# CIN kernel: head cut from five chunks to four, four-chunk shared tail starting at chunk 4, new chunk order, earlier start with PE warm-up

A Trainium2 kernel in Tile, reviewed for correctness before it was run.

## The reference

~~~python
import numpy as np
import jax
import jax.numpy as jnp
def _softmax(x, axis=-1):
    return jax.nn.softmax(x, axis=axis)
def _gelu(x):
    return jax.nn.gelu(x, approximate=True)
def _silu(x):
    return jax.nn.silu(x)
def _sigmoid(x):
    return jax.nn.sigmoid(x)
def _layernorm(x, axis=-1, eps=1e-5):
    m = jnp.mean(x, axis=axis, keepdims=True)
    v = jnp.var(x, axis=axis, keepdims=True)
    return (x - m) / jnp.sqrt(v + eps)
def _scatter_add(tgt, idx, src, axis=0):
    return tgt.at[idx].add(src)
def _segment_sum(src, seg, n):
    return jax.ops.segment_sum(src, seg, n)
kernel_name = 'mk_rec_standalone_d1_rec_5a0562'
def setup_inputs(seed: int = 0):
    np.random.seed(seed)
    _w = jnp.asarray
    def _rec_inputs():
        import jax
        import jax.numpy as jnp
        _rk = jax.random.key(seed)
        r_x = -0.000520686 + 1.00062 * jax.random.normal(jax.random.fold_in(_rk, 1), (1024, 64, 16), jnp.float32)
        return r_x
    r_x = _rec_inputs()
    def _L0_rec_setup():
        import jax, jax.numpy as jnp
        import numpy as np
        B, F, E = (2048, 64, 16)
        CROSS = [128, 128, 128]
        def _cin_forward(x, Ws, bs, fc_w, fc_b, split_half=True):
            x0 = x
            h = x
            xs = []
            n = len(Ws)
            for i in range(n):
                z = jnp.einsum('bfe,bge->bfge', x0, h)
                Bn, f0, fh, e = z.shape
                z = z.reshape(Bn, f0 * fh, e)
                y = jnp.einsum('oc,bce->boe', Ws[i], z) + bs[i][None, :, None]
                if split_half and i != n - 1:
                    half = y.shape[1] // 2
                    x_i, h = (y[:, :half, :], y[:, half:, :])
                else:
                    x_i, h = (y, y)
                xs.append(x_i)
            pooled = jnp.sum(jnp.concatenate(xs, axis=1), axis=2)
            return pooled @ fc_w.T + fc_b
        key = jax.random.key(seed)
        ks = jax.random.split(key, 16)
        x = jax.random.normal(ks[0], (B, F, E), dtype=jnp.float32)
        prev = F
        ws, bs = ([], [])
        fc_in = 0
        for i, out_ch in enumerate(CROSS):
            in_ch = F * prev
            s = 1.0 / np.sqrt(in_ch)
            ws.append(jax.random.uniform(ks[1 + 2 * i], (out_ch, in_ch), jnp.float32, -s, s))
            bs.append(jax.random.uniform(ks[2 + 2 * i], (out_ch,), jnp.float32, -s, s))
            if i != len(CROSS) - 1:
                out_ch //= 2
            prev = out_ch
            fc_in += prev
        sfc = 1.0 / np.sqrt(fc_in)
        fc_w = jax.random.uniform(ks[10], (1, fc_in), jnp.float32, -sfc, sfc)
        fc_b = jax.random.uniform(ks[11], (1,), jnp.float32, -sfc, sfc)
        return {'x': x, 'W0': ws[0], 'b0': bs[0], 'W1': ws[1], 'b1': bs[1], 'W2': ws[2], 'b2': bs[2], 'fc_w': fc_w, 'fc_b': fc_b}
    _L0_rec_all = _L0_rec_setup()
    _L0_rec_in = {k: v for k, v in _L0_rec_all.items() if k in ('W0', 'b0', 'W1', 'b1', 'W2', 'b2', 'fc_w', 'fc_b', )}
    del _L0_rec_all
    return {
        "r_x": r_x,
        "L0_rec_W0": _L0_rec_in["W0"],
        "L0_rec_b0": _L0_rec_in["b0"],
        "L0_rec_W1": _L0_rec_in["W1"],
        "L0_rec_b1": _L0_rec_in["b1"],
        "L0_rec_W2": _L0_rec_in["W2"],
        "L0_rec_b2": _L0_rec_in["b2"],
        "L0_rec_fc_w": _L0_rec_in["fc_w"],
        "L0_rec_fc_b": _L0_rec_in["fc_b"],
    }
def reference(r_x, L0_rec_W0, L0_rec_b0, L0_rec_W1, L0_rec_b1, L0_rec_W2, L0_rec_b2, L0_rec_fc_w, L0_rec_fc_b):
    import jax
    import jax.numpy as jnp
    def _L0_rec_ref(x, W0, b0, W1, b1, W2, b2, fc_w, fc_b):
        import jax, jax.numpy as jnp
        import numpy as np
        B, F, E = (2048, 64, 16)
        CROSS = [128, 128, 128]
        def _cin_forward(x, Ws, bs, fc_w, fc_b, split_half=True):
            x0 = x
            h = x
            xs = []
            n = len(Ws)
            for i in range(n):
                z = jnp.einsum('bfe,bge->bfge', x0, h)
                Bn, f0, fh, e = z.shape
                z = z.reshape(Bn, f0 * fh, e)
                y = jnp.einsum('oc,bce->boe', Ws[i], z) + bs[i][None, :, None]
                if split_half and i != n - 1:
                    half = y.shape[1] // 2
                    x_i, h = (y[:, :half, :], y[:, half:, :])
                else:
                    x_i, h = (y, y)
                xs.append(x_i)
            pooled = jnp.sum(jnp.concatenate(xs, axis=1), axis=2)
            return pooled @ fc_w.T + fc_b
        return _cin_forward(x, [W0, W1, W2], [b0, b1, b2], fc_w, fc_b)
    y = _L0_rec_ref(r_x, L0_rec_W0, L0_rec_b0, L0_rec_W1, L0_rec_b1, L0_rec_W2, L0_rec_b2, L0_rec_fc_w, L0_rec_fc_b)
    return y
~~~

## The kernel before

This version passed the check below.

~~~python
from contextlib import ExitStack
import concourse.bass as bass
import concourse.tile as tile
from concourse import mybir
from concourse._compat import with_exitstack
F32 = mybir.dt.float32
AF = mybir.ActivationFunctionType
ALU = mybir.AluOpType
AX = mybir.AxisListType
F = 64
E = 16
B = 1024
CB = 32
N = CB * E
NCH = B // CB
NI = 4
NJ = 4
NT = NI * NJ
XR = 128 + NI
EXT = 96
HEAD = [4, 5, 6, 0, 1]
NF = len(HEAD)
KEPT = HEAD[-2:]
NV = 200
FIRST = 8
SQ = slice(96, 128)
@with_exitstack
def cin_kernel(ctx, tc, xra, xrb, xh, wh, w0r, w1h, w2t, wx1, wx0, vec, out):
    nc = tc.nc
    ctx.enter_context(tc.manual_schedule())
    const = ctx.enter_context(tc.tile_pool(name="const", bufs=1))
    setup = ctx.enter_context(tc.tile_pool(name="setup", bufs=1))
    xp = ctx.enter_context(tc.tile_pool(name="xp", bufs=3))
    zp = ctx.enter_context(tc.tile_pool(name="zp", bufs=12))
    sp = ctx.enter_context(tc.tile_pool(name="sp", bufs=2))
    ps = ctx.enter_context(tc.tile_pool(name="ps", bufs=2, space=bass.MemoryType.PSUM))
    dr = ctx.enter_context(tc.tile_pool(name="dr", bufs=1, space=bass.MemoryType.DRAM))
    halves = [slice(0, F), slice(F, 128)]
    def const_tile(name, shape):
        return const.tile(shape, F32, tag=name, name=name)
    def z_tile(name):
        return zp.tile([128, NI, N], F32, tag="z", name=name)
    def flat_tile(name):
        return z_tile(name).rearrange("p i n -> p (i n)")
    def set_tile(name):
        return setup.tile([128, NI * N], F32, tag="set", name=name)
    vs = const_tile("vs", [128, NV])
    nc.scalar.dma_start(out=vs, in_=vec)
    fc2, bh1, bh2 = vs[:, 0:1], vs[:, 1:2], vs[0:64, 2:3]
    bcol, fcol, fcb = vs[:, 3:5], vs[:, 5:7], vs[0:2, 7:8]
    w0ds, fcr = vs[:, 8:72], vs[:, 72:200]
    fv2 = const_tile("fv2", [128, 32])
    nc.scalar.copy(fv2, fc2.to_broadcast([128, 32]))
    pick = const_tile("pick", [128, 4])
    nc.gpsimd.memset(pick, 0.0)
    for k in range(4):
        nc.gpsimd.memset(pick[32 * k : 32 * k + 1, k : k + 1], 1.0)
    ones = const_tile("ones", [128, 2])
    nc.gpsimd.memset(ones, 0.0)
    nc.gpsimd.memset(ones[0:64, 0:1], 1.0)
    nc.gpsimd.memset(ones[64:128, 1:2], 1.0)
    w_all = const_tile("w_all", [128, NT + 1, 192])
    w_sq = const_tile("w_sq", [128, 192])
    v1w = const_tile("v1w", [128, F])
    bd = const_tile("bd", [128, 128])
    nc.gpsimd.memset(w_all[:, NT, :], 0.0)
    nc.gpsimd.memset(bd, 0.0)
    xas, xbs, zls, xxs = {}, {}, {}, {}
    def load_xa(c, at=slice(0, NI)):
        if c not in xas or at.start == 0:
            xas[c] = xp.tile([128, NI, N], F32, tag="xa", name=f"xa_{c}")
        nc.sync.dma_start(
            out=xas[c][:, at, :],
            in_=bass.AP(
                tensor=xra.tensor, offset=c * XR * N + at.start * N,
                ap=[[N, 128], [1, (at.stop - at.start) * N]],
            ),
        )
    def load_chunk(c):
        load_xa(c)
        xb = xp.tile([128, NJ, N], F32, tag="xb", name=f"xb_{c}")
        nc.sync.dma_start(out=xb, in_=xrb[c])
        xbs[c] = [xb[:, j, :] for j in range(NJ)]
    c0, c1, c2, c3, c4 = HEAD
    xb0 = z_tile("xb0")
    w0t = z_tile("w0t")
    w2s = [flat_tile(f"w2_{k}") for k in range(2)]
    w1s = set_tile("w1s")
    load_xa(c0, slice(0, 2))
    nc.sync.dma_start(out=xb0[:, 0, :], in_=xh)
    load_xa(c0, slice(2, 4))
    nc.sync.dma_start(out=w0t[:, 0, :], in_=wh)
    nc.sync.dma_start(out=xb0[:, 1:NJ, :], in_=xrb[c0][:, 1:NJ, :])
    nc.sync.dma_start(out=w0t[:, 1:NJ, :], in_=w0r)
    xbs[c0] = [xb0[:, j, :] for j in range(NJ)]
    w0s = [w0t[:, j, :].rearrange("p (i v g) -> p i v g", v=2, g=F) for j in range(NJ)]
    load_chunk(c1)
    for k in range(2):
        nc.sync.dma_start(out=w2s[k], in_=w2t[k])
    load_chunk(c2)
    nc.sync.dma_start(out=w1s, in_=w1h)
    acc = const_tile("acc", [128, 2, NCH // 2, CB])
    hb = const_tile("hb", [128, NF, N // 2])
    accs, uus, zs, ys = {}, {}, {}, {}
    def new_acc(c, n=N):
        accs[c] = ps.tile([128, n], F32, tag="acc", name=f"acc_{c}", bufs=4)
    def product(c, j, pieces=1):
        zs[c, j] = z_tile(f"z_{c}_{j}")
        n = NI // pieces
        for i in range(0, NI, n):
            nc.vector.tensor_tensor(
                zs[c, j][:, i : i + n, :], xas[c][:, i : i + n, :],
                xbs[c][j].unsqueeze(1).to_broadcast([128, n, N]), ALU.mult,
            )
        if j == NJ - 1:
            nc.scalar.activation(zs[c, j][SQ, 0, :], xas[c][SQ, 0, :], AF.Square)
    def squares(c):
        zls[c] = xp.tile([128, N], F32, tag="zl", name=f"zl_{c}", bufs=4)
        nc.scalar.activation(zls[c][0:64], xas[c][0:64, 0, :], AF.Square)
    def last_tile(c):
        if c < FIRST:
            squares(c)
            nc.scalar.copy(zls[c][64:128], xas[c][64:128, 0, :])
        else:
            if c % 4 == 0:
                zls[c // 4] = xp.tile([128, N], F32, tag="zl", name=f"sq_{c}", bufs=4)
            at = 32 * (c % 4)
            nc.scalar.activation(zls[c // 4][at : at + 32], xas[c][0:32, 0, :], AF.Square)
        if c % 2 == 0:
            xxs[c // 2] = sp.tile([128, N], F32, tag="xx", name=f"xx_{c}", bufs=4)
        to = halves[c % 2]
        nc.scalar.copy(xxs[c // 2][to], xas[c][to, 0, :])
    def w_cols(c):
        return slice(64, 192) if c >= FIRST and c % 2 else slice(0, 128)
    def contract(c, j):
        for i in range(NI):
            t = j * NI + i
            nc.tensor.matmul(
                accs[c], w_all[:, t, w_cols(c)], zs[c, j][:, i, :],
                start=(t == 0 and (c < FIRST or c % 4 < 2)),
                stop=(t == NT - 1 and c >= FIRST and c % 4 >= 2),
            )
    def contract_last(c):
        nc.tensor.matmul(accs[c], w_all[:, NT, 0:128], zls[c], start=False, stop=True)
    def contract_shared(first):
        for r in range(4):
            c, at = first + r, slice(32 * r, 32 * r + 32)
            nc.tensor.matmul(
                accs[c], w_sq[at, w_cols(c)], zls[first // 4][at], start=(r >= 2), stop=(r < 2),
                tile_position=(32 * r, 0),
            )
        for k in (first // 2, first // 2 + 1):
            ys[k] = ps.tile([128, N], F32, tag="y", name=f"y_{k}")
            for n in range(2):
                c, rows, q = 2 * k + n, halves[n], halves[1 - n]
                nc.tensor.matmul(
                    accs[c][q], v1w[rows], xxs[k][rows], start=False, stop=(c % 4 < 2),
                    skip_group_check=True,
                )
            for rows in halves:
                nc.tensor.matmul(ys[k][rows], bd[rows, rows], xxs[k][rows], start=True, stop=True)
    H2 = N // 2
    def half_contract(c, part, j):
        cols = slice(part * F, (part + 1) * F)
        rows = slice(0, F) if part == 0 and j == NJ else slice(0, 128)
        for t in (NT,) if j == NJ else range(j * NI, (j + 1) * NI):
            z = zls[c] if t == NT else zs[c, j][:, t % NI, :]
            for n in range(2):
                nc.tensor.matmul(
                    accs[c][halves[n]], w_all[rows, t, cols], z[rows, n * H2 : (n + 1) * H2],
                    start=(t == 0), stop=(t == NT),
                )
    def keep_h1(c):
        nc.scalar.activation(hb[:, HEAD.index(c), :], accs[c], AF.Identity, bias=bh1)
    def uu_tile(k):
        if k not in uus:
            uus[k] = sp.tile([128, 2, N], F32, tag="uu", name=f"uu_{k}")
        return uus[k]
    def factors(c):
        uu = uu_tile(c // 2)[halves[c % 2], 0, :]
        if c in HEAD:
            for n in range(2):
                at = halves[n]
                nc.vector.tensor_tensor(
                    uu[:, n * H2 : (n + 1) * H2], accs[c][at], hb[at, HEAD.index(c), :], ALU.mult
                )
            return
        h = halves[c % 2 if c >= FIRST else 0]
        q = sp.tile([128, N], F32, tag="q", name=f"q_{c}")
        nc.scalar.copy(q[h], accs[c][64 - h.start : 128 - h.start])
        nc.vector.scalar_tensor_tensor(uu, accs[c][h], bh1[h], q[h], ALU.add, ALU.mult)
    def v0x(k):
        ys[k] = ps.tile([128, N], F32, tag="y", name=f"y_{k}")
        nc.tensor.matmul(ys[k], bd, xxs[k], start=True, stop=True)
    def x_v0x(k):
        nc.vector.scalar_tensor_tensor(uu_tile(k)[:, 1, :], ys[k], cx, xxs[k], ALU.add, ALU.mult)
    def sums(k, rows=slice(0, 128), parts=slice(0, 2)):
        nc.vector.tensor_reduce(
            acc[rows, parts, k, :],
            uus[k][rows, parts].rearrange("p k (b e) -> p k b e", e=E),
            AX.X,
            ALU.add,
        )
    def h1_weights(j):
        nc.vector.tensor_tensor(
            w_all[:, j * NI : (j + 1) * NI, 0:64], w0s[j][:, :, 0, :], w0s[j][:, :, 1, :], ALU.add
        )
    new_acc(c0, H2)
    squares(c0)
    for j in range(NJ):
        product(c0, j, 2 if j == 0 else 1)
        if j == NJ - 1:
            nc.vector.memset(w0s[j][SQ, 0, 1, :], 0.0)
        h1_weights(j)
    nc.vector.tensor_copy(w_all[0:32, NT, 0:64], w0ds[0:32])
    for j in range(NJ + 1):
        half_contract(c0, 0, j)
    keep_h1(c0)
    squares(c1)
    load_chunk(c3)
    v2r = flat_tile("v2r")[:, 0:1024].rearrange("p (n c) -> p n c", n=2)
    v2t = const_tile("v2t", [128, F])
    for n in range(2):
        pv = ps.tile([128, 512], F32, tag="set", name=f"pv2_{n}")
        for k in range(4):
            nc.tensor.matmul(
                pv[32 * k : 32 * k + 32], fv2, w2s[n][:, k * 512 : (k + 1) * 512],
                start=True, stop=True,
                tile_position=(0, 32 * k),
            )
        nc.scalar.copy(v2r[:, n, :], pv)
    new_acc(c1, H2)
    for j in range(NJ - 1):
        product(c1, j)
    for j in range(2):
        half_contract(c1, 0, j)
    pt = ps.tile([128, F // 4, 4], F32, tag="acc", name="pt", bufs=4)
    v2q = v2r.rearrange("p n (s o) -> p (n s) o", o=F)
    for q in range(F // 4):
        for to in halves:
            nc.tensor.matmul(pt[to, q, :], v2q[:, q, :], pick, start=True, stop=True)
    nc.scalar.copy(v2t, pt.rearrange("p q k -> p (q k)"))
    product(c1, NJ - 1)
    half_contract(c1, 0, 2)
    load_chunk(c4)
    m_sb = z_tile("m_sb")
    pms = [ps.tile([128, N], F32, tag=("set", "y")[m // 2], name=f"pm_{m}") for m in range(NI)]
    for m in (0, 1):
        for n in range(2):
            for h in range(2):
                nc.tensor.matmul(
                    pms[m + 2 * n][halves[h ^ n]], v2t[halves[h]],
                    w1s[halves[h], (m + 2 * n) * N : (m + 2 * n + 1) * N], start=True, stop=True,
                )
    for m in range(NI):
        nc.scalar.copy(m_sb[:, m, :], pms[m])
    for j in range(3, NJ + 1):
        half_contract(c1, 0, j)
    md = dr.tile([EXT, EXT, F], F32, tag="md", name="md")
    row = EXT * F
    def m_ap(f1, f2, dims):
        return bass.AP(tensor=md.tensor, offset=md.offset + f1 * row + f2 * F, ap=dims)
    m_rows = m_sb.rearrange("p m c -> p (m c)")
    for half, queue in enumerate((nc.sync, nc.scalar)):
        queue.dma_start(
            out=m_ap(0, 32 * half, [[row, F], [1, 32 * F]]), in_=m_rows[halves[half]]
        )
    nc.scalar.dma_start(out=m_ap(64, 32, [[row, 32], [1, 32 * F]]), in_=m_rows[64:96])
    nc.sync.dma_start(out=m_ap(32, 64, [[row, 32], [1, 32 * F]]), in_=m_rows[32:64])
    nc.sync.dma_start(out=m_ap(64, 64, [[row, 32], [1, 4 * F]]), in_=m_rows[0:32, 0 : 4 * F])
    nc.sync.dma_start(
        out=m_ap(64, 68, [[row, 4], [4 * F, 7], [1, 4 * F]]),
        in_=m_rows[0:4, 4 * F :].rearrange("p (k c) -> p k c", c=4 * F),
    )
    keep_h1(c1)
    squares(c2)
    for c in KEPT:
        last_tile(c)
    def head(c):
        new_acc(c, H2)
        for j in range(NJ):
            product(c, j)
        for j in range(NJ + 1):
            half_contract(c, 0, j)
        keep_h1(c)
    head(c2)
    ms = set_tile("ms").rearrange("p (v t g) -> p v t g", v=2, g=F)
    def skewed(f1, f2, dims):
        at = len(dims) - 2
        return m_ap(f1, f2, dims[:at] + [[row + F, F]] + dims[at:])
    for half in range(2):
        (nc.sync, nc.scalar)[half].dma_start(
            out=ms[halves[half], 0].rearrange("p (j i) g -> p j (i g)", i=NI),
            in_=skewed(16 * half + 4, 0, [[4 * row, NJ], [1, NI * F]]),
        )
    for i in range(NI):
        for half in range(2):
            queue = nc.scalar if half and i < 2 else nc.sync
            queue.dma_start(
                out=ms[halves[half], 1].rearrange("p (j i) g -> p j i g", i=NI)[:, :, i, :],
                in_=skewed(i, 16 * half + 4, [[4 * F, NJ], [1, F]]),
            )
    dg = const_tile("dg", [128, F])
    nc.sync.dma_start(out=dg[SQ], in_=m_ap(32, 32, [[row + F, 32], [1, F]]))
    nc.sync.dma_start(out=w_sq[:, 64:128], in_=m_ap(0, 0, [[0, 4], [row + F, 32], [1, F]]))
    head(c3)
    new_acc(c4, H2)
    for j in range(NJ - 1):
        product(c4, j)
        half_contract(c4, 0, j)
    nc.vector.tensor_tensor(w_all[:, 0:NT, 64:128], ms[:, 0], ms[:, 1], ALU.add)
    nc.vector.tensor_copy(w_all[SQ, (NJ - 1) * NI, 64:128], dg[SQ])
    nc.vector.tensor_copy(w_all[0:32, NT, 64:128], w_sq[0:32, 64:128])
    product(c4, NJ - 1)
    load_chunk(2)
    w1x = flat_tile("w1x")
    nc.sync.dma_start(out=w1x, in_=wx1)
    new_acc(c3, H2)
    for j in range(NJ):
        half_contract(c3, 1, j)
    for j in range(NJ - 1, NJ + 1):
        half_contract(c4, 0, j)
    keep_h1(c4)
    new_acc(c4, H2)
    for j in range(NJ):
        half_contract(c4, 1, j)
    def weigh(w, fc, out):
        nk, n = out.shape[-1], fc.shape[-1]
        w = w.rearrange("p (k c) -> p k c", c=n)
        nc.vector.tensor_tensor(w, w, fc.unsqueeze(1).to_broadcast([128, nk, n]), ALU.mult)
        nc.vector.tensor_reduce(out, w, AX.X, ALU.add)
    last_tile(2)
    for j in range(NJ):
        product(2, j)
    v1h = const_tile("v1h", [128, 32])
    weigh(w1x, fcr[:, 64:128], v1h)
    for to in halves:
        for n in range(2):
            nc.vector.tensor_copy(v1w[to, 32 * n : 32 * n + 32], v1h[halves[n]])
    nc.scalar.copy(w_all[64:128, NT, 64:128], v1w[64:128])
    nc.scalar.copy(w_all[:, 0:NT, 128:192], w_all[:, 0:NT, 0:64])
    for to in (slice(0, 64), slice(128, 192)):
        nc.scalar.copy(w_sq[:, to], w0ds)
    load_chunk(3)
    w0x = flat_tile("w0x")
    nc.sync.dma_start(out=w0x, in_=wx0)
    cx = const_tile("cx", [128, 1])
    pcx = ps.tile([128, 1], F32, tag="set", name="pcx")
    for to in halves:
        nc.tensor.matmul(pcx[to], v2t[0:64], bh2, start=True, stop=True)
    nc.scalar.copy(cx, pcx)
    cst = const_tile("cst", [2, 1])
    pc = ps.tile([2, 1], F32, tag="set", name="pc")
    for j in range(2):
        nc.tensor.matmul(
            pc, fcol[:, j : j + 1].to_broadcast([128, 2]), bcol[:, j : j + 1],
            start=(j == 0), stop=(j == 1),
        )
    nc.scalar.activation(cst, pc, AF.Identity, bias=fcb, scale=float(E))
    last_tile(3)
    for j in range(NJ):
        product(3, j)
    v0h = const_tile("v0h", [128, 32])
    weigh(w0x, fcr[:, 0:64], v0h)
    for to in halves:
        for n in range(2):
            nc.vector.tensor_copy(bd[to, to.start + 32 * n : to.start + 32 * n + 32], v0h[halves[n]])
    NP = NCH // 2
    po = ps.tile([2, NP, CB], F32, tag="set", name="po")
    res = const_tile("res", [2, NP, CB])
    outs = out.rearrange("(k h b) o -> h k (b o)", h=2, b=CB)
    def pool(pairs, part):
        nc.tensor.matmul(
            po[:, pairs, :], ones, acc[:, part, pairs, :],
            start=(part == 1), stop=(part == 0), skip_group_check=True,
        )
    def finish(pairs):
        nc.scalar.activation(res[:, pairs, :], po[:, pairs, :], AF.Identity, bias=cst)
        nc.scalar.dma_start(out=outs[:, pairs, :], in_=res[:, pairs, :])
    order = list(range(2, NCH))
    first, last = slice(0, NP - 1), slice(NP - 1, NP)
    for s, c in enumerate(order):
        k, shared = c // 2, c >= FIRST
        if s + 2 < len(order):
            ahead = order[s + 2]
            load_chunk(ahead)
            last_tile(ahead)
            for j in range(NJ):
                product(ahead, j)
        if not shared or c % 4 < 2:
            new_acc(c, H2 if c in HEAD else N)
        for j in range(NJ):
            if j == 2:
                if s == 0:
                    for n in KEPT:
                        half_contract(n, 1, NJ)
                if s == 1:
                    v0x(0)
                if c % 2 and not shared:
                    v0x(k)
                if s == len(order) - 1:
                    pool(first, 1)
                    pool(first, 0)
            if c in HEAD:
                half_contract(c, 1, j)
            else:
                contract(c, j)
        if c in HEAD:
            half_contract(c, 1, NJ)
        elif not shared:
            contract_last(c)
        elif c % 4 == 1:
            for n in (1, 2):
                new_acc(c + n)
            contract_shared(c - 1)
        if s == len(order) - 1:
            finish(first)
        if s == 0:
            for n in KEPT:
                factors(n)
        elif not shared or c % 4 in (0, 3):
            factors(order[s - 1])
        elif c % 4 == 2:
            factors(c - 2)
            factors(c - 1)
            x_v0x(k - 1)
            x_v0x(k)
        if s == 1:
            x_v0x(0)
            sums(0)
        if c % 2 and not shared:
            x_v0x(k)
        elif s and c % 2 == 0:
            sums(k - 1)
    sums(NP - 1, parts=slice(1, 2))
    sums(NP - 1, slice(0, 64), slice(0, 1))
    pool(last, 1)
    factors(NCH - 1)
    sums(NP - 1, slice(64, 128), slice(0, 1))
    pool(last, 0)
    finish(last)
def kernel(r_x, L0_rec_W0, L0_rec_b0, L0_rec_W1, L0_rec_b1, L0_rec_W2, L0_rec_b2, L0_rec_fc_w, L0_rec_fc_b):
    import numpy as np
    import concourse.bacc as bacc
    from concourse.bass_utils import run_bass_kernel_spmd as run
    p = np.arange(128)[:, None]
    t = np.arange(NT)[None, :]
    f = (p % F + t % NI) % F
    g = (p % F + 16 * (p // F) + 4 * (t // NI + 1)) % F
    x = np.asarray(r_x).reshape(NCH, CB, F, E).transpose(0, 2, 1, 3).reshape(NCH, F, N)
    xra = x[:, np.arange(XR) % F]
    xrb = x[:, g[:, ::NI]]
    w0 = np.asarray(L0_rec_W0).reshape(128, F, F)
    w1 = np.asarray(L0_rec_W1).reshape(128, F, F)
    w2 = np.asarray(L0_rec_W2).reshape(128, F, F)
    w0p = np.stack([w0[64:, f, g], w0[64:, g, f]]).transpose(2, 3, 0, 1)
    d = np.arange(32)
    w0p[SQ, NT - NI, 0] = w0[64:, 32 + d, 32 + d].T
    w0p = w0p.reshape(128, NJ, N)
    w1q = w1[64:].reshape(64, 2, 2, 16 * F)
    w1q = np.stack([w1q[:, :, 0], w1q[:, ::-1, 1]], axis=2).transpose(1, 0, 2, 3).reshape(128, 32 * F)
    b0, b1, b2 = (np.asarray(b) for b in (L0_rec_b0, L0_rec_b1, L0_rec_b2))
    fc = np.asarray(L0_rec_fc_w)[0]
    vec = np.concatenate([
        np.stack([
            fc[128:], np.tile(b0[64:], 2), np.tile(b1[64:], 2), np.concatenate([b0[:64], b1[:64]]),
            b2, fc[:128], fc[128:], np.full(128, np.asarray(L0_rec_fc_b)[0]),
        ], axis=1),
        np.tile(w0[64:, d, d].T, (4, 1)),
        np.tile(fc[:128], (128, 1)),
    ], axis=1)
    def summed(w):
        return w.reshape(w.shape[0], F, 2, 32).transpose(2, 1, 3, 0).reshape(128, -1)
    ins = {
        "xra": xra,
        "xrb": xrb,
        "xh": xrb[HEAD[0], :, 0],
        "wh": w0p[:, 0],
        "w0r": w0p[:, 1:],
        "w1h": w1q,
        "w2t": w2.reshape(128, 2, 8, 4, F).transpose(1, 0, 3, 2, 4).reshape(2, 128, 32 * F),
        "wx1": summed(w1[:64]),
        "wx0": summed(w0[:64]),
        "vec": vec,
    }
    nc = bacc.Bacc("TRN2", target_bir_lowering=False, num_devices=1)
    arrays, args = {}, []
    for name, a in ins.items():
        a = np.ascontiguousarray(a)
        arrays[f"in_{name}"] = a
        args.append(nc.dram_tensor(f"in_{name}", a.shape, mybir.dt.from_np(a.dtype), kind="ExternalInput").ap())
    o = nc.dram_tensor("out_0", (B, 1), F32, kind="ExternalOutput").ap()
    with tile.TileContext(nc) as tc:
        cin_kernel(tc, *args, o)
    r = run(nc, [arrays], core_ids=[0])
    return r.results[0]["out_0"]
~~~

## The change

The head now handles chunks 2, 3, 0 and 1, and every other chunk goes through the shared path that contracts the square terms of four chunks together, so the separate `contract_last` path disappears. Chunks 4 to 7 run first in the main loop, then 2 and 3 finish their second half, then 8 to 31. Start-up is shortened by loading one slice of chunk 2 first, splitting its first product, building the first weights earlier, and running twelve zero matmuls to warm the PE. The second operand of `ms` is loaded evenly from the SP and ACT queues.

~~~diff
--- before.py
+++ after.py
@@ -17,13 +17,13 @@
 NJ = 4
 NT = NI * NJ
 XR = 128 + NI
 EXT = 96
-HEAD = [4, 5, 6, 0, 1]
+HEAD = [2, 3, 0, 1]
 NF = len(HEAD)
 KEPT = HEAD[-2:]
 NV = 200
-FIRST = 8
+FIRST = 4
 SQ = slice(96, 128)
 @with_exitstack
 def cin_kernel(ctx, tc, xra, xrb, xh, wh, w0r, w1h, w2t, wx1, wx0, vec, out):
     nc = tc.nc
@@ -64,9 +64,12 @@
     v1w = const_tile("v1w", [128, F])
     bd = const_tile("bd", [128, 128])
     nc.gpsimd.memset(w_all[:, NT, :], 0.0)
     nc.gpsimd.memset(bd, 0.0)
-    xas, xbs, zls, xxs = {}, {}, {}, {}
+    pw = ps.tile([128, 128], F32, tag="y", name="pw")
+    for k in range(12):
+        nc.tensor.matmul(pw, bd, bd, start=True, stop=True)
+    xas, xbs, zls, xxs, sqs = {}, {}, {}, {}, {}
     def load_xa(c, at=slice(0, NI)):
         if c not in xas or at.start == 0:
             xas[c] = xp.tile([128, NI, N], F32, tag="xa", name=f"xa_{c}")
         nc.sync.dma_start(
@@ -80,17 +83,18 @@
         load_xa(c)
         xb = xp.tile([128, NJ, N], F32, tag="xb", name=f"xb_{c}")
         nc.sync.dma_start(out=xb, in_=xrb[c])
         xbs[c] = [xb[:, j, :] for j in range(NJ)]
-    c0, c1, c2, c3, c4 = HEAD
+    c0, c1, c2, c3 = HEAD
     xb0 = z_tile("xb0")
     w0t = z_tile("w0t")
     w2s = [flat_tile(f"w2_{k}") for k in range(2)]
     w1s = set_tile("w1s")
-    load_xa(c0, slice(0, 2))
+    load_xa(c0, slice(0, 1))
     nc.sync.dma_start(out=xb0[:, 0, :], in_=xh)
+    nc.sync.dma_start(out=w0t[:, 0, :], in_=wh)
+    load_xa(c0, slice(1, 2))
     load_xa(c0, slice(2, 4))
-    nc.sync.dma_start(out=w0t[:, 0, :], in_=wh)
     nc.sync.dma_start(out=xb0[:, 1:NJ, :], in_=xrb[c0][:, 1:NJ, :])
     nc.sync.dma_start(out=w0t[:, 1:NJ, :], in_=w0r)
     xbs[c0] = [xb0[:, j, :] for j in range(NJ)]
     w0s = [w0t[:, j, :].rearrange("p (i v g) -> p i v g", v=2, g=F) for j in range(NJ)]
@@ -103,16 +107,16 @@
     hb = const_tile("hb", [128, NF, N // 2])
     accs, uus, zs, ys = {}, {}, {}, {}
     def new_acc(c, n=N):
         accs[c] = ps.tile([128, n], F32, tag="acc", name=f"acc_{c}", bufs=4)
-    def product(c, j, pieces=1):
-        zs[c, j] = z_tile(f"z_{c}_{j}")
-        n = NI // pieces
-        for i in range(0, NI, n):
-            nc.vector.tensor_tensor(
-                zs[c, j][:, i : i + n, :], xas[c][:, i : i + n, :],
-                xbs[c][j].unsqueeze(1).to_broadcast([128, n, N]), ALU.mult,
-            )
+    def product(c, j, first=0, last=NI):
+        if first == 0:
+            zs[c, j] = z_tile(f"z_{c}_{j}")
+        at = slice(first, last)
+        nc.vector.tensor_tensor(
+            zs[c, j][:, at, :], xas[c][:, at, :],
+            xbs[c][j].unsqueeze(1).to_broadcast([128, last - first, N]), ALU.mult,
+        )
         if j == NJ - 1:
             nc.scalar.activation(zs[c, j][SQ, 0, :], xas[c][SQ, 0, :], AF.Square)
     def squares(c):
         zls[c] = xp.tile([128, N], F32, tag="zl", name=f"zl_{c}", bufs=4)
@@ -122,11 +126,11 @@
             squares(c)
             nc.scalar.copy(zls[c][64:128], xas[c][64:128, 0, :])
         else:
             if c % 4 == 0:
-                zls[c // 4] = xp.tile([128, N], F32, tag="zl", name=f"sq_{c}", bufs=4)
+                sqs[c // 4] = xp.tile([128, N], F32, tag="zl", name=f"sq_{c}", bufs=4)
             at = 32 * (c % 4)
-            nc.scalar.activation(zls[c // 4][at : at + 32], xas[c][0:32, 0, :], AF.Square)
+            nc.scalar.activation(sqs[c // 4][at : at + 32], xas[c][0:32, 0, :], AF.Square)
         if c % 2 == 0:
             xxs[c // 2] = sp.tile([128, N], F32, tag="xx", name=f"xx_{c}", bufs=4)
         to = halves[c % 2]
         nc.scalar.copy(xxs[c // 2][to], xas[c][to, 0, :])
@@ -136,18 +140,15 @@
         for i in range(NI):
             t = j * NI + i
             nc.tensor.matmul(
                 accs[c], w_all[:, t, w_cols(c)], zs[c, j][:, i, :],
-                start=(t == 0 and (c < FIRST or c % 4 < 2)),
-                stop=(t == NT - 1 and c >= FIRST and c % 4 >= 2),
+                start=(t == 0 and c % 4 < 2), stop=(t == NT - 1 and c % 4 >= 2),
             )
-    def contract_last(c):
-        nc.tensor.matmul(accs[c], w_all[:, NT, 0:128], zls[c], start=False, stop=True)
     def contract_shared(first):
         for r in range(4):
             c, at = first + r, slice(32 * r, 32 * r + 32)
             nc.tensor.matmul(
-                accs[c], w_sq[at, w_cols(c)], zls[first // 4][at], start=(r >= 2), stop=(r < 2),
+                accs[c], w_sq[at, w_cols(c)], sqs[first // 4][at], start=(r >= 2), stop=(r < 2),
                 tile_position=(32 * r, 0),
             )
         for k in (first // 2, first // 2 + 1):
             ys[k] = ps.tile([128, N], F32, tag="y", name=f"y_{k}")
@@ -184,9 +185,9 @@
                 nc.vector.tensor_tensor(
                     uu[:, n * H2 : (n + 1) * H2], accs[c][at], hb[at, HEAD.index(c), :], ALU.mult
                 )
             return
-        h = halves[c % 2 if c >= FIRST else 0]
+        h = halves[c % 2]
         q = sp.tile([128, N], F32, tag="q", name=f"q_{c}")
         nc.scalar.copy(q[h], accs[c][64 - h.start : 128 - h.start])
         nc.vector.scalar_tensor_tensor(uu, accs[c][h], bh1[h], q[h], ALU.add, ALU.mult)
     def v0x(k):
@@ -206,10 +207,14 @@
             w_all[:, j * NI : (j + 1) * NI, 0:64], w0s[j][:, :, 0, :], w0s[j][:, :, 1, :], ALU.add
         )
     new_acc(c0, H2)
     squares(c0)
-    for j in range(NJ):
-        product(c0, j, 2 if j == 0 else 1)
+    product(c0, 0, 0, 1)
+    h1_weights(0)
+    product(c0, 0, 1, 2)
+    product(c0, 0, 2, 4)
+    for j in range(1, NJ):
+        product(c0, j)
         if j == NJ - 1:
             nc.vector.memset(w0s[j][SQ, 0, 1, :], 0.0)
         h1_weights(j)
     nc.vector.tensor_copy(w_all[0:32, NT, 0:64], w0ds[0:32])
@@ -241,9 +246,8 @@
             nc.tensor.matmul(pt[to, q, :], v2q[:, q, :], pick, start=True, stop=True)
     nc.scalar.copy(v2t, pt.rearrange("p q k -> p (q k)"))
     product(c1, NJ - 1)
     half_contract(c1, 0, 2)
-    load_chunk(c4)
     m_sb = z_tile("m_sb")
     pms = [ps.tile([128, N], F32, tag=("set", "y")[m // 2], name=f"pm_{m}") for m in range(NI)]
     for m in (0, 1):
         for n in range(2):
@@ -294,45 +298,35 @@
             in_=skewed(16 * half + 4, 0, [[4 * row, NJ], [1, NI * F]]),
         )
     for i in range(NI):
         for half in range(2):
-            queue = nc.scalar if half and i < 2 else nc.sync
+            queue = (nc.sync, nc.scalar)[half]
             queue.dma_start(
                 out=ms[halves[half], 1].rearrange("p (j i) g -> p j i g", i=NI)[:, :, i, :],
                 in_=skewed(i, 16 * half + 4, [[4 * F, NJ], [1, F]]),
             )
     dg = const_tile("dg", [128, F])
     nc.sync.dma_start(out=dg[SQ], in_=m_ap(32, 32, [[row + F, 32], [1, F]]))
     nc.sync.dma_start(out=w_sq[:, 64:128], in_=m_ap(0, 0, [[0, 4], [row + F, 32], [1, F]]))
     head(c3)
-    new_acc(c4, H2)
-    for j in range(NJ - 1):
-        product(c4, j)
-        half_contract(c4, 0, j)
     nc.vector.tensor_tensor(w_all[:, 0:NT, 64:128], ms[:, 0], ms[:, 1], ALU.add)
     nc.vector.tensor_copy(w_all[SQ, (NJ - 1) * NI, 64:128], dg[SQ])
     nc.vector.tensor_copy(w_all[0:32, NT, 64:128], w_sq[0:32, 64:128])
-    product(c4, NJ - 1)
-    load_chunk(2)
+    load_chunk(FIRST)
     w1x = flat_tile("w1x")
     nc.sync.dma_start(out=w1x, in_=wx1)
-    new_acc(c3, H2)
-    for j in range(NJ):
-        half_contract(c3, 1, j)
-    for j in range(NJ - 1, NJ + 1):
-        half_contract(c4, 0, j)
-    keep_h1(c4)
-    new_acc(c4, H2)
-    for j in range(NJ):
-        half_contract(c4, 1, j)
+    for c in KEPT:
+        new_acc(c, H2)
+        for j in range(NJ):
+            half_contract(c, 1, j)
     def weigh(w, fc, out):
         nk, n = out.shape[-1], fc.shape[-1]
         w = w.rearrange("p (k c) -> p k c", c=n)
         nc.vector.tensor_tensor(w, w, fc.unsqueeze(1).to_broadcast([128, nk, n]), ALU.mult)
         nc.vector.tensor_reduce(out, w, AX.X, ALU.add)
-    last_tile(2)
+    last_tile(FIRST)
     for j in range(NJ):
-        product(2, j)
+        product(FIRST, j)
     v1h = const_tile("v1h", [128, 32])
     weigh(w1x, fcr[:, 64:128], v1h)
     for to in halves:
         for n in range(2):
@@ -340,9 +334,9 @@
     nc.scalar.copy(w_all[64:128, NT, 64:128], v1w[64:128])
     nc.scalar.copy(w_all[:, 0:NT, 128:192], w_all[:, 0:NT, 0:64])
     for to in (slice(0, 64), slice(128, 192)):
         nc.scalar.copy(w_sq[:, to], w0ds)
-    load_chunk(3)
+    load_chunk(FIRST + 1)
     w0x = flat_tile("w0x")
     nc.sync.dma_start(out=w0x, in_=wx0)
     cx = const_tile("cx", [128, 1])
     pcx = ps.tile([128, 1], F32, tag="set", name="pcx")
@@ -356,11 +350,11 @@
             pc, fcol[:, j : j + 1].to_broadcast([128, 2]), bcol[:, j : j + 1],
             start=(j == 0), stop=(j == 1),
         )
     nc.scalar.activation(cst, pc, AF.Identity, bias=fcb, scale=float(E))
-    last_tile(3)
+    last_tile(FIRST + 1)
     for j in range(NJ):
-        product(3, j)
+        product(FIRST + 1, j)
     v0h = const_tile("v0h", [128, 32])
     weigh(w0x, fcr[:, 0:64], v0h)
     for to in halves:
         for n in range(2):
@@ -376,40 +370,38 @@
         )
     def finish(pairs):
         nc.scalar.activation(res[:, pairs, :], po[:, pairs, :], AF.Identity, bias=cst)
         nc.scalar.dma_start(out=outs[:, pairs, :], in_=res[:, pairs, :])
-    order = list(range(2, NCH))
+    order = [4, 5, 6, 7, 2, 3] + list(range(8, NCH))
     first, last = slice(0, NP - 1), slice(NP - 1, NP)
     for s, c in enumerate(order):
-        k, shared = c // 2, c >= FIRST
+        k, head = c // 2, c in HEAD
         if s + 2 < len(order):
             ahead = order[s + 2]
             load_chunk(ahead)
             last_tile(ahead)
             for j in range(NJ):
                 product(ahead, j)
-        if not shared or c % 4 < 2:
-            new_acc(c, H2 if c in HEAD else N)
+        if head or c % 4 < 2:
+            new_acc(c, H2 if head else N)
         for j in range(NJ):
             if j == 2:
                 if s == 0:
                     for n in KEPT:
                         half_contract(n, 1, NJ)
                 if s == 1:
                     v0x(0)
-                if c % 2 and not shared:
+                if head and c % 2:
                     v0x(k)
                 if s == len(order) - 1:
                     pool(first, 1)
                     pool(first, 0)
-            if c in HEAD:
+            if head:
                 half_contract(c, 1, j)
             else:
                 contract(c, j)
-        if c in HEAD:
+        if head:
             half_contract(c, 1, NJ)
-        elif not shared:
-            contract_last(c)
         elif c % 4 == 1:
             for n in (1, 2):
                 new_acc(c + n)
             contract_shared(c - 1)
@@ -417,22 +409,23 @@
             finish(first)
         if s == 0:
             for n in KEPT:
                 factors(n)
-        elif not shared or c % 4 in (0, 3):
+        elif head or c % 4 in (0, 3):
             factors(order[s - 1])
+            if order[s - 1] % 2:
+                sums(order[s - 1] // 2)
         elif c % 4 == 2:
             factors(c - 2)
             factors(c - 1)
             x_v0x(k - 1)
             x_v0x(k)
+            sums(k - 1)
         if s == 1:
             x_v0x(0)
             sums(0)
-        if c % 2 and not shared:
+        if head and c % 2:
             x_v0x(k)
-        elif s and c % 2 == 0:
-            sums(k - 1)
     sums(NP - 1, parts=slice(1, 2))
     sums(NP - 1, slice(0, 64), slice(0, 1))
     pool(last, 1)
     factors(NCH - 1)
~~~

## The check

The check is the build for the chip, then a run in the instruction-level simulator with its race detector on. The run must end, and the outputs must be finite and agree with the reference within bounds. The ways it can end:

A. it passes
B. a data race: two accesses to the same memory (SBUF, PSUM or DRAM) that nothing orders, a PSUM bank conflict among them
C. a semaphore race: a wait that different increments can meet, or an increment or clear that is not ordered with a wait and can change what the wait sees
D. deadlock or hang: instructions wait on each other for ever, whether the build finds the cycle, the simulator stops, or the run times out
E. NaN or inf turns up in an output or on the way
F. wrong values: finite, but they differ from the reference by more than the check allows
G. a read of memory that was never written or still holds another tile's data, or an access out of bounds
H. the build refuses the kernel: no space, an operand or instruction that the hardware rules do not allow, or a check of the builder such as low-precision accumulation
I. the chip stops the program with an error

## The review, before the run

The order of risk is slot pressure from the new chunk order, then stale dictionary entries, accumulation flags and start-up pieces.

**PSUM tag `y`, two slots: the least trusted place.** At s=1 (c=5), `v0x(0)` writes `ys[0]` at j==2. `contract_shared(4)` then writes `ys[2]` and `ys[3]`, and only afterwards does `if s == 1: x_v0x(0)` read `ys[0]`. Three tiles compete for two slots, so the first write of `ys[3]` must wait for a reader that stands later in the code. The old order never needed this: at s=1 it held only `ys[0]` and `ys[1]`.

Is it a cycle between engines? PE waits at `ys[3]` for `x_v0x(0)` on Vector. In s=1, Vector has only `product(7, j)` before it. Those need z slots freed by `contract(4, j)` in s=0. `x_v0x(0)` itself needs `v0x(0)`, which PE has already issued, plus `xxs[0]`, `cx` and `uus[0]`. Nothing there waits for `ys[3]`. If `manual_schedule` fixes order per engine, this costs a stall. If it demands slots in one global program order, the build reports a deadlock.

**`acc`, four slots.**
- Accumulators 0 and 1 stay until `factors(n)` at s=0, and 4 makes three.
- At s=1, chunks 4, 5, 6 and 7 make exactly four, after 0 and 1 are read.
- At s=4, chunks 7 and 2 are live; at s=6, 3 and 8. Each earlier reader precedes the new allocation in the code.
- The three tags use 4+2+2 banks, the eight the PSUM page of the Trainium skill gives.

**`z`, twelve slots.** At s=0 `product(6, 3)` brings z_4, z_5 and z_6 to twelve. `w1x` and `w0x` are already consumed by `weigh`, and the z tiles of 0 and 1 by `half_contract(c, 1, j)`. The old version had the same peak.

**`xa`, `xb`, `zl`, `xx`, `uu`.**
- `xa_1` reuses chunk 2's slot, `xa_4` chunk 3's and `xa_5` chunk 0's, each after its last product.
- `squares(c2)` followed by `last_tile(0)` makes two `zl_0` tiles. The first is never read and only wastes a slot.
- The fifth `zl` tile finds `zl_2` free.
- `xxs` order is 0, 2, 3, 1, 4; `xxs[4]` comes after `x_v0x(0)`.
- `uus` order is 0, 2, 3, 1, with `sums` freeing each before the third use.

**Stale names.** `sqs` is now separate from `zls`, so group 4 (index 1) cannot overwrite the kept `zls[1]`. The boolean `head` replaces the function only after `head(c3)` has run. Chunks 2 and 3 are reloaded, multiplied and given new `zls` at s=2 and s=3.

**Results complete.** `sums` runs for 0 at s=1, 2 at s=2, 3 at s=4 and 1 at s=6. From then on even k runs at c%4==2 and odd k at c%4==0. All of 0 to 14 precede `pool(first, …)`; 15 follows the loop. `x_v0x` covers every k once, before its sum.

**Accumulation flags.** Every caller of `contract` now has c ≥ 4. Chunks with c%4<2 start in `contract` and stop in `contract_shared`; the others do the reverse. This is the old shared scheme with the dead case removed.

**Shared operands.** `last_tile(7)` runs in s=1 before `contract_shared(4)`, so all 128 rows of `sqs[1]` and both halves of `xxs[2]` and `xxs[3]` are written. `w_sq`, `v1w`, `bd` and the third `w_all` column block are ready before the loop.

**Start-up.** The three `load_xa` pieces cover 0:1, 1:2 and 2:4. `product(c0, 0, …)` covers the same ranges, and only `first == 0` allocates. The squares row is still overwritten at j=3. `pw` reads zeroed `bd`, and `pm_3` can take its bank. `bd` is rewritten later on Vector, ordered after those reads.

**DMA queue change.** The DRAM accesses of `md` are the same; only the issuer for i=2 and i=3 changes. No SP write of `md` waits on those ACT loads.

**Space and numerics.** `hb` shrinks by 1 KiB per partition and the formula is unchanged.

Chances: A 0.60, B 0.03, C 0.01, D 0.25, E 0.01, F 0.03, G 0.03, H 0.03, I 0.01.

Forecast: A

## The result

The version passed the check. It also gave the right result on a Trainium2 chip.

## An earlier try

An earlier version of this change read memory that it had not written, or went out of bounds:

~~~text
RuntimeError: Attempt to read data for sbuf tensor sq_4_504 (id: 58) accessed memory that's partially uninitialized
~~~

From that version to this one:

~~~diff
--- before.py
+++ after.py
@@ -68,7 +68,7 @@
     pw = ps.tile([128, 128], F32, tag="y", name="pw")
     for k in range(12):
         nc.tensor.matmul(pw, bd, bd, start=True, stop=True)
-    xas, xbs, zls, xxs = {}, {}, {}, {}
+    xas, xbs, zls, xxs, sqs = {}, {}, {}, {}, {}
     def load_xa(c, at=slice(0, NI)):
         if c not in xas or at.start == 0:
             xas[c] = xp.tile([128, NI, N], F32, tag="xa", name=f"xa_{c}")
@@ -127,9 +127,9 @@
             nc.scalar.copy(zls[c][64:128], xas[c][64:128, 0, :])
         else:
             if c % 4 == 0:
-                zls[c // 4] = xp.tile([128, N], F32, tag="zl", name=f"sq_{c}", bufs=4)
+                sqs[c // 4] = xp.tile([128, N], F32, tag="zl", name=f"sq_{c}", bufs=4)
             at = 32 * (c % 4)
-            nc.scalar.activation(zls[c // 4][at : at + 32], xas[c][0:32, 0, :], AF.Square)
+            nc.scalar.activation(sqs[c // 4][at : at + 32], xas[c][0:32, 0, :], AF.Square)
         if c % 2 == 0:
             xxs[c // 2] = sp.tile([128, N], F32, tag="xx", name=f"xx_{c}", bufs=4)
         to = halves[c % 2]
@@ -147,7 +147,7 @@
         for r in range(4):
             c, at = first + r, slice(32 * r, 32 * r + 32)
             nc.tensor.matmul(
-                accs[c], w_sq[at, w_cols(c)], zls[first // 4][at], start=(r >= 2), stop=(r < 2),
+                accs[c], w_sq[at, w_cols(c)], sqs[first // 4][at], start=(r >= 2), stop=(r < 2),
                 tile_position=(32 * r, 0),
             )
         for k in (first // 2, first // 2 + 1):
~~~

## Why

**Names of the square tiles.** This is the place the earlier try decides. It stored the group tile in `zls[c // 4]`, the same dictionary that `squares` fills as `zls[c]`. With `FIRST = 4` the first group has key 4 // 4 = 1, which is also kept chunk 1.

`last_tile(1)` makes `zls[1]` before the heads of 0 and 1, and part 0 reads it in `head(c3)`. Then `last_tile(FIRST)` replaced that entry with `sq_4` and wrote rows 0:32. `last_tile(FIRST + 1)` wrote rows 32:64, and `last_tile(6)` at s=0 wrote rows 64:96. Later in s=0, `half_contract(n, 1, NJ)` with n=1 reads `zls[c]` over rows 0:128. Rows 96:128 belong to `last_tile(7)`, which runs at s=1. The tool message names `sq_4` and "partially uninitialized", which fits.

A second clash waited behind it. `last_tile(8)` runs at the top of s=4 and has key 2. `half_contract(2, 1, NJ)` reads `zls[2]` at the end of that trip. With `FIRST = 8`, key 2 was taken only at s=4 of the old order, after `contract_last(2)` at s=0. Storing the group tiles in `sqs` removes both clashes.

**PSUM tag `y`, two slots.** At s=1 the code first writes `ys[0]` in `v0x(0)`, then `ys[2]` and `ys[3]` in `contract_shared(4)`, and only then reads `ys[0]` in `x_v0x(0)`. PE stands at the first write of `ys[3]` until a slot is free.

In this trip Vector has only `product(7, j)` before `x_v0x(0)`. Those products need z slots last read by `contract(4, j)` at s=0. `x_v0x(0)` needs `ys[0]`, which PE wrote earlier in the trip. No Vector work ahead of the release needs `ys[3]` or any PE work behind it, so there is no cycle. Placing `x_v0x(3)` on Vector ahead of both `x_v0x(0)` and `x_v0x(2)` would have made one (not run).

**PSUM tag `acc`, four slots.** Taken in turn, `acc_6` and `acc_7` reuse the banks of the kept 0 and 1, read by `factors(n)` at s=0. Chunk 2 at s=4 and chunk 3 at s=5 reuse those of 4 and 5, read at s=2. Chunks 8 to 11 reuse those of 6, 7, 2 and 3, read at s=3, 4, 5 and 6. Every reader stands earlier in the code than the new writer.

**Which pair is summed.** The rule `sums(k - 1)` assumed consecutive chunks. The new one is `sums(order[s - 1] // 2)` after an odd chunk, plus `sums(k - 1)` for c % 4 == 2. With the unchanged `sums(0)` at s=1, it gives pairs 0, 2, 3 and 1 at s=1, 2, 4 and 6, then 4 at s=8, and so on to 14. The old rule would have called `sums(0)` again at s=4 and never `sums(1)`, leaving part of `acc` unwritten for `pool(first, …)` (not run). With two `uu` slots, the new sums also come in time: `uu_3` follows `sums(0)` and `uu_1` follows `sums(2)`.

**Split first product.** `if first == 0` makes the tile once for the three pieces 0:1, 1:2 and 2:4. Allocating on each call would have scattered the pieces over three tiles (not run).

**Accumulation.** All callers of `contract` are now shared chunks, so `c % 4` alone decides `start` and `stop`, as it already did for c ≥ 8.

The runs do not isolate the `y` wait, the queue change for `ms` or the warm-up matmuls, and give no error margin and no timing.

## On a chip

In `contract_shared`, the four `tile_position=(32 * r, 0)` matmuls write four different banks, but each of those banks then takes a 64-row `v1w` product, which for r = 1 and r = 2 comes from other rows of the array. The PSUM page of the Trainium skill says that different row tiles cannot access one bank at the same time, and that such writes of one tiling mode into one bank and quadrant raised an error or gave silently wrong sums. The products here mix 32-row and 64-row tiles, a case for which that page reports no measurement, and whether the simulator models it is not shown. The right result on the chip speaks for this code as it stands, but not for another placement or timing.

## The review in hindsight

The forecast was right. The sentence that matters most is "`sqs` is now separate from `zls`, so group 4 (index 1) cannot overwrite the kept `zls[1]`". It names exactly the clash on which the earlier try failed. It stops at the first key: group 8 (index 2) would also have replaced `zls[2]` at s=4, before chunk 2's last read in the same trip.

The `y` slots were called the least trusted place. The review closed them by listing what Vector must finish before `x_v0x(0)` and finding nothing that needs `ys[3]`. The remaining 0.25 on deadlock rested on whether a slot may be granted before its releasing reader appears in code order; the passing build answers that for this kernel.

The sums were counted correctly. The review did not say that the old `sums(k - 1)` rule would have skipped pair 1, which is the reason the rule had to change.

## What to carry to other kernels

When a threshold or a trip order changes, check every dictionary that holds tiles under two kinds of index, here chunk number and group number. For each key, compare the place in the code, within the trip too, of the last read with that of the next assignment, because a clash that the old order hid can surface. Replace rules such as "the previous pair is k - 1" with the actual predecessor in the order. Where a slot's releasing reader stands later in the code than the next writer, list that reader and everything ahead of it on its own engine and confirm that none of it needs, directly or through another engine, the new tile or anything that stands behind the waiting write on the writer's engine.
